# Mixture-of-experts kernel with routed tiles: depth of the tile ring buffers (RING from 8 to 16)

A Trainium2 kernel in raw Bass, reviewed for correctness before it was run.

## The reference

~~~python
import numpy as np
import jax
import jax.numpy as jnp
def _softmax(x, axis=-1):
    return jax.nn.softmax(x, axis=axis)
def _gelu(x):
    return jax.nn.gelu(x, approximate=True)
def _silu(x):
    return jax.nn.silu(x)
def _sigmoid(x):
    return jax.nn.sigmoid(x)
def _layernorm(x, axis=-1, eps=1e-05):
    m = jnp.mean(x, axis=axis, keepdims=True)
    v = jnp.var(x, axis=axis, keepdims=True)
    return (x - m) / jnp.sqrt(v + eps)
def _scatter_add(tgt, idx, src, axis=0):
    return tgt.at[idx].add(src)
def _segment_sum(src, seg, n):
    return jax.ops.segment_sum(src, seg, n)
kernel_name = 'mk_cond_seq_d1_seqx_r8_09b598'
def setup_inputs(seed: int=0):
    np.random.seed(seed)
    _w = jnp.asarray
    def _rec_inputs():
        import jax
        import jax.numpy as jnp
        _rk = jax.random.key(seed)
        x = -0.0002928 + 1 * jax.random.normal(jax.random.fold_in(_rk, 1), (128, 32, 128), jnp.float32)
        _lenS = 32 - jax.random.randint(jax.random.fold_in(_rk, 7), (128,), 0, max(1, 32 // 4) + 1, jnp.int32)
        _lenS2 = 32 - jax.random.randint(jax.random.fold_in(_rk, 8), (128,), 0, max(1, 32 // 4) + 1, jnp.int32)
        itok_B_6_14 = jax.random.randint(jax.random.fold_in(_rk, 11), (128,), 6, 15, jnp.int32)
        return (x, itok_B_6_14)
    x, itok_B_6_14 = _rec_inputs()
    def _L0_cond_setup():
        import jax, jax.numpy as jnp
        import numpy as np
        D = 128
        E = 8
        FF = 512
        TOPK = 2
        S = 32
        SE = 64
        SH = 128
        B, T = (2, 256)
        def _forward(x, subject_ids, ln_g, ln_b, subj_emb, hyp_w1, hyp_b1, hyp_w2, hyp_b2, sty_w1, sty_b1, sty_w2, sty_b2, router_w, exp_w1, exp_b1, exp_w2, exp_b2):
            mu = x.mean(-1, keepdims=True)
            var = x.var(-1, keepdims=True)
            h = (x - mu) * jax.lax.rsqrt(var + 1e-05) * ln_g + ln_b
            m_t = h.mean(1, keepdims=True)
            v_t = h.var(1, keepdims=True)
            h_norm = (h - m_t) * jax.lax.rsqrt(v_t + 1e-08)
            se = subj_emb[subject_ids]
            hyp = jax.nn.relu(se @ hyp_w1 + hyp_b1) @ hyp_w2 + hyp_b2
            sty = jax.nn.relu(hyp @ sty_w1 + sty_b1) @ sty_w2 + sty_b2
            gamma, beta = jnp.split(sty, 2, axis=-1)
            gamma = jax.nn.softplus(gamma) + 1e-08
            h = h_norm * gamma[:, None, :] + beta[:, None, :]
            h_flat = h.reshape(-1, D)
            probs = jax.nn.softmax(h_flat @ router_w, axis=-1)
            gates, idx = jax.lax.top_k(probs, TOPK)
            gates = gates / gates.sum(-1, keepdims=True)
            N = h_flat.shape[0]
            combine = jnp.zeros((N, E), h_flat.dtype).at[jnp.arange(N)[:, None], idx].add(gates)
            hid = jax.nn.relu(jnp.einsum('nd,edf->nef', h_flat, exp_w1) + exp_b1)
            eout = jnp.einsum('nef,efd->ned', hid, exp_w2) + exp_b2
            y = jnp.einsum('ned,ne->nd', eout, combine)
            return x + y.reshape(x.shape)
        key = jax.random.key(seed)
        ks = jax.random.split(key, 16)
        n = lambda k, sh, s=0.02: jax.random.normal(k, sh, dtype=jnp.float32) * s
        return {'x': jax.random.normal(ks[0], (B, T, D), dtype=jnp.float32), 'subject_ids': jax.random.randint(ks[1], (B,), 0, S), 'ln_g': jnp.ones((D,), jnp.float32), 'ln_b': jnp.zeros((D,), jnp.float32), 'subj_emb': n(ks[2], (S, SE)), 'hyp_w1': n(ks[3], (SE, SH), 1.0 / np.sqrt(SE)), 'hyp_b1': jnp.zeros((SH,), jnp.float32), 'hyp_w2': n(ks[4], (SH, SH), 1.0 / np.sqrt(SH)), 'hyp_b2': jnp.zeros((SH,), jnp.float32), 'sty_w1': n(ks[5], (SH, SH // 2), 1.0 / np.sqrt(SH)), 'sty_b1': jnp.zeros((SH // 2,), jnp.float32), 'sty_w2': n(ks[6], (SH // 2, 2 * D), 1.0 / np.sqrt(SH // 2)), 'sty_b2': jnp.zeros((2 * D,), jnp.float32), 'router_w': n(ks[7], (D, E), 1.0 / np.sqrt(D)), 'exp_w1': n(ks[8], (E, D, FF), 1.0 / np.sqrt(D)), 'exp_b1': jnp.zeros((E, FF), jnp.float32), 'exp_w2': n(ks[9], (E, FF, D), 1.0 / np.sqrt(FF)), 'exp_b2': jnp.zeros((E, D), jnp.float32)}
    _L0_cond_all = _L0_cond_setup()
    _L0_cond_in = {k: v for k, v in _L0_cond_all.items() if k in ('ln_g', 'ln_b', 'subj_emb', 'hyp_w1', 'hyp_b1', 'hyp_w2', 'hyp_b2', 'sty_w1', 'sty_b1', 'sty_w2', 'sty_b2', 'router_w', 'exp_w1', 'exp_b1', 'exp_w2', 'exp_b2')}
    del _L0_cond_all
    return {'x': x, 'itok_B_6_14': itok_B_6_14, 'L0_cond_ln_g': _L0_cond_in['ln_g'], 'L0_cond_ln_b': _L0_cond_in['ln_b'], 'L0_cond_subj_emb': _L0_cond_in['subj_emb'], 'L0_cond_hyp_w1': _L0_cond_in['hyp_w1'], 'L0_cond_hyp_b1': _L0_cond_in['hyp_b1'], 'L0_cond_hyp_w2': _L0_cond_in['hyp_w2'], 'L0_cond_hyp_b2': _L0_cond_in['hyp_b2'], 'L0_cond_sty_w1': _L0_cond_in['sty_w1'], 'L0_cond_sty_b1': _L0_cond_in['sty_b1'], 'L0_cond_sty_w2': _L0_cond_in['sty_w2'], 'L0_cond_sty_b2': _L0_cond_in['sty_b2'], 'L0_cond_router_w': _L0_cond_in['router_w'], 'L0_cond_exp_w1': _L0_cond_in['exp_w1'], 'L0_cond_exp_b1': _L0_cond_in['exp_b1'], 'L0_cond_exp_w2': _L0_cond_in['exp_w2'], 'L0_cond_exp_b2': _L0_cond_in['exp_b2']}
def reference(x, itok_B_6_14, L0_cond_ln_g, L0_cond_ln_b, L0_cond_subj_emb, L0_cond_hyp_w1, L0_cond_hyp_b1, L0_cond_hyp_w2, L0_cond_hyp_b2, L0_cond_sty_w1, L0_cond_sty_b1, L0_cond_sty_w2, L0_cond_sty_b2, L0_cond_router_w, L0_cond_exp_w1, L0_cond_exp_b1, L0_cond_exp_w2, L0_cond_exp_b2):
    import jax
    import jax.numpy as jnp
    def _L0_cond_ref(x, subject_ids, ln_g, ln_b, subj_emb, hyp_w1, hyp_b1, hyp_w2, hyp_b2, sty_w1, sty_b1, sty_w2, sty_b2, router_w, exp_w1, exp_b1, exp_w2, exp_b2):
        import jax, jax.numpy as jnp
        import numpy as np
        D = 128
        E = 8
        FF = 512
        TOPK = 2
        S = 32
        SE = 64
        SH = 128
        B, T = (2, 256)
        def _forward(x, subject_ids, ln_g, ln_b, subj_emb, hyp_w1, hyp_b1, hyp_w2, hyp_b2, sty_w1, sty_b1, sty_w2, sty_b2, router_w, exp_w1, exp_b1, exp_w2, exp_b2):
            mu = x.mean(-1, keepdims=True)
            var = x.var(-1, keepdims=True)
            h = (x - mu) * jax.lax.rsqrt(var + 1e-05) * ln_g + ln_b
            m_t = h.mean(1, keepdims=True)
            v_t = h.var(1, keepdims=True)
            h_norm = (h - m_t) * jax.lax.rsqrt(v_t + 1e-08)
            se = subj_emb[subject_ids]
            hyp = jax.nn.relu(se @ hyp_w1 + hyp_b1) @ hyp_w2 + hyp_b2
            sty = jax.nn.relu(hyp @ sty_w1 + sty_b1) @ sty_w2 + sty_b2
            gamma, beta = jnp.split(sty, 2, axis=-1)
            gamma = jax.nn.softplus(gamma) + 1e-08
            h = h_norm * gamma[:, None, :] + beta[:, None, :]
            h_flat = h.reshape(-1, D)
            probs = jax.nn.softmax(h_flat @ router_w, axis=-1)
            gates, idx = jax.lax.top_k(probs, TOPK)
            gates = gates / gates.sum(-1, keepdims=True)
            N = h_flat.shape[0]
            combine = jnp.zeros((N, E), h_flat.dtype).at[jnp.arange(N)[:, None], idx].add(gates)
            hid = jax.nn.relu(jnp.einsum('nd,edf->nef', h_flat, exp_w1) + exp_b1)
            eout = jnp.einsum('nef,efd->ned', hid, exp_w2) + exp_b2
            y = jnp.einsum('ned,ne->nd', eout, combine)
            return x + y.reshape(x.shape)
        return _forward(x, subject_ids, ln_g, ln_b, subj_emb, hyp_w1, hyp_b1, hyp_w2, hyp_b2, sty_w1, sty_b1, sty_w2, sty_b2, router_w, exp_w1, exp_b1, exp_w2, exp_b2)
    x = _L0_cond_ref(x, itok_B_6_14, L0_cond_ln_g, L0_cond_ln_b, L0_cond_subj_emb, L0_cond_hyp_w1, L0_cond_hyp_b1, L0_cond_hyp_w2, L0_cond_hyp_b2, L0_cond_sty_w1, L0_cond_sty_b1, L0_cond_sty_w2, L0_cond_sty_b2, L0_cond_router_w, L0_cond_exp_w1, L0_cond_exp_b1, L0_cond_exp_w2, L0_cond_exp_b2)
    return x
_drawn_inputs = setup_inputs
def setup_inputs(seed=0):
    import zlib
    import numpy as np
    out = dict(_drawn_inputs(seed))
    spreads = {'L0_cond_ln_g': (1.0, 0.2),
     'L0_cond_ln_b': (0.0, 0.1),
     'L0_cond_hyp_b1': (0.0, 0.1),
     'L0_cond_hyp_b2': (0.0, 0.1),
     'L0_cond_sty_b1': (0.0, 0.1),
     'L0_cond_sty_b2': (0.0, 0.1),
     'L0_cond_exp_b1': (0.0, 0.1),
     'L0_cond_exp_b2': (0.0, 0.1)}
    factors = {}
    for name, (base, spread) in spreads.items():
        noise = np.random.default_rng([zlib.crc32(name.encode()), seed]).standard_normal(out[name].shape)
        drawn = base * np.exp(spread * noise) if base else spread * noise
        out[name] = jnp.asarray(drawn.astype(out[name].dtype))
    for name, factor in factors.items():
        out[name] = (out[name] * factor).astype(out[name].dtype)
    return out
~~~

## The kernel before

This version passed the check below.

~~~python
import concourse.bass as bass
from concourse import mybir
from contextlib import ExitStack
B, T, D = 128, 32, 128
E, FF = 8, 512
SE, SH, S2 = 64, 128, 64
P = 128
FC = FF // P
TOPK = 2
GROUP_T = (12, 20)
GROUPS = len(GROUP_T)
T0 = (0, 12, 32)
LOAD_T = 8
CHUNK = 4
NCH = T // CHUNK
ROW = D + 2
MIN_TILES = [TOPK * n * B // P for n in GROUP_T]
TILES = [m + E - 1 for m in MIN_TILES]
NT = sum(TILES)
REGION = [n * B + P for n in GROUP_T]
GROUP_ROWS = [E * r + (E - 1) * P for r in REGION]
GROUP_AT = [0, GROUP_ROWS[0]]
TABLE_ROWS = sum(GROUP_ROWS)
AHEAD = 10
SPREAD = TILES[0] - 6
MEAN_PE, VAR_PE = 5, 5
NOWHERE = 1 << 20
RING = 8
EPS_LN, EPS_IN, EPS_SP = 1e-5, 1e-8, 1e-8
BIG = 1e30
def later(i, n):
    return i >= n if isinstance(i, int) else True
def is_tile(i):
    return 0 <= i < NT if isinstance(i, int) else True
def each_tile(eng, n_tiles, step):
    for k in range(RING):
        step(0, k)
    with eng.Fori(1, NT // RING, 1) as turn:
        for k in range(RING):
            step(turn, k)
    for i in range(NT // RING * RING, n_tiles):
        step(i // RING, i % RING)
def conditional_moe_kernel(nc, x, ids, ln_g, ln_b, subj_emb, hyp_w1, hyp_b1, hyp_w2, hyp_b2,
                           sty_w1, sty_b1, sty_w2, sty_b2, router_w, exp_w1, exp_b1, exp_w2, exp_b2, out):
    fp32, i32 = mybir.dt.float32, mybir.dt.int32
    ALU, ACT, AX = mybir.AluOpType, mybir.ActivationFunctionType, mybir.AxisListType
    ctx = ExitStack()
    with ctx:
        def sb(name, shape, dt=fp32):
            return ctx.enter_context(nc.sbuf_tensor(name, shape, dt))
        def sem(name):
            return ctx.enter_context(nc.semaphore(name))
        rows = nc.dram_tensor("rows", [TABLE_ROWS, ROW], fp32, kind="Internal").ap()
        results = nc.dram_tensor("results", [TOPK * B * T, D], fp32, kind="Internal").ap()
        X = sb("X", [P, T, D])
        Z = sb("Z", [P, T, D])
        Q = sb("Q", [P, T, D])
        H = sb("H", [P, T, ROW])
        W1 = sb("W1", [P, E * FF])
        W2 = sb("W2", [P, E * FC * D])
        b1raw = sb("b1raw", [E * FC, P])
        B1 = sb("B1", [P, E * FC])
        B2 = sb("B2", [P, E * D])
        ident = sb("ident", [P, P])
        lower = sb("lower", [P, P])
        ones = sb("ones", [P, max(GROUP_T) * E])
        filling = sb("filling", [P, ROW])
        idx = sb("idx", [P, 1], i32)
        se = sb("se", [P, SE])
        seT = sb("seT", [SE, P])
        hyp1T = sb("hyp1T", [SH, P])
        hyp2T = sb("hyp2T", [SH, P])
        sty1T = sb("sty1T", [S2, P])
        w_hyp1 = sb("w_hyp1", [SE, SH])
        w_hyp2 = sb("w_hyp2", [SH, SH])
        w_sty1 = sb("w_sty1", [SH, S2])
        w_sty2 = sb("w_sty2", [S2, 2 * D])
        b_hyp1 = sb("b_hyp1", [SH, 1])
        b_hyp2 = sb("b_hyp2", [SH, 1])
        b_sty1 = sb("b_sty1", [S2, 1])
        b_sty2 = sb("b_sty2", [1, 2 * D])
        w_router = sb("w_router", [D, E])
        gB = sb("gB", [P, D])
        bB = sb("bB", [P, D])
        stats = sb("stats", [P, T, 6])
        st = sb("st", [P, 6, T])
        gam = sb("gam", [P, 4, D])
        co = sb("co", [P, 10, D])
        mk = sb("mk", [P, TOPK, T * E])
        rt = sb("rt", [P, 6, T * E])
        rs = sb("rs", [P, 12, T])
        gate = sb("gate", [P, TOPK, T])
        tie = sb("tie", [P, E])
        tie_i = sb("tie_i", [P, E], i32)
        both = sb("both", [P, E * T])
        scan = sb("scan", [P, GROUPS + E * T])
        cnt = sb("cnt", [P, 4, GROUPS * E])
        first = sb("first", [P, GROUPS * E])
        first_i = sb("first_i", [P, GROUPS * E], i32)
        place = sb("place", [P, TOPK, T], i32)
        tt = sb("tt", [1, 6, GROUPS * E])
        tt_i = sb("tt_i", [1, 2, GROUPS * E], i32)
        tw = sb("tw", [1, 2, max(TILES) * E])
        at = sb("at", [1, max(TILES)])
        at_i = sb("at_i", [1, max(TILES)], i32)
        tn = sb("tn", [1, 4, max(TILES)])
        row_of = sb("row_of", [1, NT], i32)
        bias_of = sb("bias_of", [1, NT], i32)
        expert_of = sb("expert_of", [1, NT], i32)
        fill_at = sb("fill_at", [1, GROUPS * E], i32)
        tile_in = sb("tile_in", [P, RING, ROW])
        hT = sb("hT", [P, 2, P])
        w1_tile = sb("w1_tile", [P, 2, FF])
        hid = sb("hid", [P, 2, FC, P])
        y = sb("y", [P, RING, D])
        ps = ctx.enter_context(nc.psum_tensor("ps", [P, 8, 512], fp32))
        pSeT, pHyp1, pHyp2, pSty1 = ps[0:SE, 0, 0:P], ps[0:SH, 0, P:2 * P], ps[0:SH, 0, 2 * P:3 * P], ps[0:S2, 0, 3 * P:4 * P]
        pSty = ps[:, 1, 0:2 * D]
        pMean, pVar = ps[:, 2, :], ps[:, 3, :]
        pLogit = ps[:, 1, 2 * D:2 * D + T * E]
        pCount = ps[:, 0, 0:2 * GROUPS * E]
        pHT = [ps[:, 4 + n, :] for n in range(4)]
        pHid = [ps[:, 2 * n:2 * n + 2, 0:2 * P].rearrange("p b (c r) -> p b c r", r=P) for n in range(2)]
        pB1 = ps[:, 0, P:P + E * FC]
        pTile, pY = [ps[:, 4 + n, 0:P] for n in range(2)], [ps[:, 6 + n, 0:D] for n in range(2)]
        x_in = [sem(f"x_in{c}") for c in range(T // LOAD_T)]
        ids_in, se_in, style_in, norm_in = sem("ids_in"), sem("se_in"), sem("style_in"), sem("norm_in")
        w1_in, w2_in, b1_in, b2_in = sem("w1_in"), sem("w2_in"), sem("b1_in"), sem("b2_in")
        ident_ready, consts = sem("ident_ready"), sem("consts")
        pool_step, dve_step, act_step = sem("pool_step"), sem("dve_step"), sem("act_step")
        seT_ps, seT_sb, hyp1_ps, hyp1_sb, hyp2_ps, hyp2_sb, sty1_ps, sty1_sb, sty_ps = (
            sem(n) for n in ("seT_ps", "seT_sb", "hyp1_ps", "hyp1_sb", "hyp2_ps", "hyp2_sb", "sty1_ps", "sty1_sb", "sty_ps"))
        gamma_ln = sem("gamma_ln")
        var_ready, sd_ready, rsd_ready, z_ready, z_act, mean_ps = (
            sem(n) for n in ("var_ready", "sd_ready", "rsd_ready", "z_ready", "z_act", "mean_ps"))
        zc_ready, sq_ready, var_ps, vt_ready, sdt_ready = (
            sem(n) for n in ("zc_ready", "sq_ready", "var_ps", "vt_ready", "sdt_ready"))
        h_ready, hT_ps, hT_sb, logit_ps = sem("h_ready"), sem("hT_ps"), sem("hT_sb"), sem("logit_ps")
        d_ready, exp_ready, runs_ready, count_ps = sem("d_ready"), sem("exp_ready"), sem("runs_ready"), sem("count_ps")
        second_ready = sem("second_ready")
        place_ready, gate_ready, fill_ready, tiles_ready = (
            sem(n) for n in ("place_ready", "gate_ready", "fill_ready", "tiles_ready"))
        b1_ps, b1_sb = sem("b1_ps"), sem("b1_sb")
        sent = [[sem(f"sent{c}_{k}") for k in range(TOPK)] for c in range(NCH)]
        filled = [sem(f"filled{g}") for g in range(GROUPS)]
        loaded = [sem(f"loaded{n}") for n in range(RING)]
        returned = [sem(f"returned{n}") for n in range(RING)]
        to_return = sem("to_return")
        tile_ps, tile_sb, hid_ps, hid_sb, y_ps, y_sum, y_sb = (
            sem(n) for n in ("tile_ps", "tile_sb", "hid_ps", "hid_sb", "y_ps", "y_sum", "y_sb"))
        to_bias = sem("to_bias")
        back_in = [[sem(f"back{c}_{k}") for k in range(TOPK)] for c in range(NCH)]
        sum_ready, out_early, out_ready, out_done = (
            sem(n) for n in ("sum_ready", "out_early", "out_ready", "out_done"))
        block = ctx.enter_context(nc.Block())
        def tiles_left(n):
            return 16 * n
        chunks_of = [range(T0[g] // CHUNK, T0[g + 1] // CHUNK) for g in range(GROUPS)]
        res = results.rearrange("(k b t) d -> k b t d", k=TOPK, b=B)
        @block.sync
        def _(sp):
            for c in range(T // LOAD_T):
                t = slice(c * LOAD_T, (c + 1) * LOAD_T)
                sp.dma_start(X[:, t, :], x[:, t, :]).then_inc(x_in[c], 16)
            sp.wait_ge(style_in, 16 * 8)
            sp.wait_ge(se_in, 16)
            sp.dma_start(W1[:, :].rearrange("d (e f) -> d e f", e=E), exp_w1.rearrange("e d f -> d e f")).then_inc(w1_in, 16)
            sp.dma_start(b1raw[:, :], exp_b1.rearrange("e (c p) -> (e c) p", p=P)).then_inc(b1_in, 16)
            sp.dma_start(B2[:, :], exp_b2.rearrange("(a e) d -> a (e d)", a=1).to_broadcast([P, E * D])).then_inc(b2_in, 16)
            sp.dma_start(W2[:, :].rearrange("p (n d) -> p n d", d=D), exp_w2.rearrange("e (c p) d -> p (e c) d", p=P)).then_inc(w2_in, 16)
            sp.wait_ge(consts, 1)
            for g in range(GROUPS):
                r = GROUP_AT[g] + E * REGION[g]
                sp.dma_start(rows[r:r + (E - 1) * P, :].rearrange("(n p) w -> p n w", p=P),
                             filling[:, :].rearrange("p (a w) -> p a w", a=1).to_broadcast([P, E - 1, ROW])).then_inc(filled[g], 16)
            def fill(g):
                sp.wait_ge(fill_ready, g + 1)
                for e in range(E):
                    j = g * E + e
                    r = sp.value_load(fill_at[0:1, j:j + 1], min_val=0, max_val=TABLE_ROWS - P)
                    sp.dma_start(rows[bass.ds(r, P), :], filling[:, :]).then_inc(filled[g], 16)
            fill(0)
            fill(1)
            def load(turn, k):
                i = turn * RING + k
                r = sp.value_load(row_of[0:1, bass.ds(i, 1)], min_val=0, max_val=TABLE_ROWS - P)
                if later(turn, 1):
                    sp.wait_ge(returned[k], tiles_left(turn))
                sp.dma_start(tile_in[:, k, :], rows[bass.ds(r, P), :]).then_inc(loaded[k], 16)
            def loads(first, last):
                lo, hi = max(-(-first // RING), 1), last // RING
                for i in range(first, min(lo * RING, last)):
                    load(i // RING, i % RING)
                if hi > lo:
                    with sp.Fori(lo, hi, 1) as turn:
                        for k in range(RING):
                            load(turn, k)
                for i in range(max(hi, lo) * RING, last):
                    load(i // RING, i % RING)
            def group_written(g):
                for c in chunks_of[g]:
                    for k in range(TOPK):
                        sp.wait_ge(sent[c][k], 16 * CHUNK)
                sp.wait_ge(filled[g], 16 * (E + 1))
            def results_back(g):
                for c in chunks_of[g]:
                    t = slice(c * CHUNK, (c + 1) * CHUNK)
                    sp.dma_start(Z[:, t, :], res[0][:, t, :]).then_inc(back_in[c][0], 16)
                    sp.dma_start(Q[:, t, :], res[1][:, t, :]).then_inc(back_in[c][1], 16)
            def put_out(c):
                t = slice(c * CHUNK, (c + 1) * CHUNK)
                sp.dma_start(out[:, t, :], X[:, t, :]).then_inc(out_done, 16)
            sp.wait_ge(tiles_ready, 1)
            group_written(0)
            loads(0, TILES[0])
            sp.wait_ge(tiles_ready, 2)
            group_written(1)
            early = NT // RING * RING - 2 * RING
            loads(TILES[0], early)
            for n in range(RING):
                sp.wait_ge(returned[n], tiles_left(len(range(n, TILES[0], RING))))
            results_back(0)
            loads(early, NT)
            for n, c in enumerate(chunks_of[0]):
                sp.wait_ge(out_early, n + 1)
                put_out(c)
            for n in range(RING):
                sp.wait_ge(returned[n], tiles_left(len(range(n, NT, RING))))
            results_back(1)
            for n, c in enumerate(chunks_of[1]):
                sp.wait_ge(out_ready, n + 1)
                put_out(c)
            sp.wait_ge(out_done, 16 * NCH)
        @block.gpsimd
        def _(pool):
            steps = [0]
            def settle(ins):
                steps[0] += 1
                ins.then_inc(pool_step, 1)
                pool.wait_ge(pool_step, steps[0])
            settle(pool.memset(ident[:, :], 0.0))
            pool.affine_select(out=ident[:, :], in_=ident[:, :], compare_op=ALU.not_equal, fill=1.0,
                               base=0, pattern=[[-1, P]], channel_multiplier=1).then_inc(ident_ready, 1)
            pool.memset(ones[:, :], 1.0).then_inc(ident_ready, 1)
            pool.wait_ge(ids_in, 16)
            pool.indirect_dma_start(out=se[:, :], out_offset=None, in_=subj_emb[:, :],
                                    in_offset=bass.IndirectOffsetOnAxis(ap=idx[:, 0:1], axis=0)).then_inc(se_in, 16)
            pool.memset(lower[:, :], 1.0)
            pool.memset(scan[:, :], 0.0)
            settle(pool.memset(filling[:, :], 0.0))
            pool.iota(filling[:, D + 1:D + 2].bitcast(i32), [[0, 1]], base=NOWHERE, channel_multiplier=0)
            pool.affine_select(out=lower[:, :], in_=lower[:, :], compare_op=ALU.is_gt, fill=0.0,
                               base=0, pattern=[[1, P]], channel_multiplier=-1)
            pool.iota(at_i[:, :], [[P, max(TILES)]], base=0, channel_multiplier=0)
            for g in range(GROUPS):
                pool.iota(first_i[:, g * E:(g + 1) * E], [[REGION[g], E]], base=GROUP_AT[g] - 1, channel_multiplier=0)
            settle(pool.iota(tie_i[:, :], [[-1, E]], base=E, channel_multiplier=0))
            pool.tensor_copy(at[:, :], at_i[:, :])
            pool.tensor_copy(first[:, :], first_i[:, :])
            pool.tensor_copy(tie[:, :], tie_i[:, :]).then_inc(consts, 1)
            settle(pool.iota(H[:, :, D + 1:D + 2].bitcast(i32), [[1, T], [0, 1]], base=0, channel_multiplier=T))
            def send(t, k):
                pool.indirect_dma_start(out=rows[:, :], out_offset=bass.IndirectOffsetOnAxis(ap=place[:, k, t:t + 1], axis=0),
                                        in_=H[:, t, :], in_offset=None).then_inc(sent[t // CHUNK][k], 16)
            def turn_over(c):
                pool.wait_ge(sent[c][0], 16 * CHUNK)
                t = slice(c * CHUNK, (c + 1) * CHUNK)
                pool.iota(H[:, t, D + 1:D + 2].bitcast(i32), [[1, CHUNK], [0, 1]], base=B * T + c * CHUNK, channel_multiplier=T)
                settle(pool.tensor_copy(H[:, t, D:D + 1], gate[:, 1, t].rearrange("p (t a) -> p t a", a=1)))
            def sends(g, which):
                n = GROUP_T[g]
                for s in which:
                    k, t = s // n, T0[g] + s % n
                    if s == 0:
                        pool.wait_ge(h_ready, T0[g + 1] // CHUNK)
                        pool.wait_ge(place_ready, 2 * g + 2)
                        pool.wait_ge(gate_ready, g + 1)
                    if k == 1 and t % CHUNK == 0:
                        turn_over(t // CHUNK)
                    send(t, k)
            limit = pool.to_reg(TOPK * B * T - 1)
            def give_back(turn, k):
                i = turn * RING + k
                pool.wait_ge(y_sb, i + 1)
                if not isinstance(i, int):
                    pool.sem_inc(to_return, 1)
                pool.indirect_dma_start(out=results[:, :],
                                        out_offset=bass.IndirectOffsetOnAxis(ap=tile_in[:, k, D + 1:D + 2].bitcast(i32), axis=0),
                                        in_=y[:, k, :], in_offset=None,
                                        bounds_check=limit, oob_is_err=False).then_inc(returned[k], 16)
            sends(0, range(TOPK * GROUP_T[0]))
            sends(1, range(AHEAD))
            left = TOPK * GROUP_T[1] - AHEAD
            for i in range(TILES[0]):
                give_back(i // RING, i % RING)
                done, now = (left * min(a, SPREAD) // SPREAD for a in (i, i + 1))
                sends(1, range(AHEAD + done, AHEAD + now))
            for i in range(TILES[0], -(-TILES[0] // RING) * RING):
                give_back(i // RING, i % RING)
            last_turns = (NT // RING - 1) * RING
            with pool.Fori(-(-TILES[0] // RING), NT // RING - 1, 1) as turn:
                for k in range(RING):
                    give_back(turn, k)
            for i in range(last_turns, NT):
                give_back(i // RING, i % RING)
                n, which = divmod(i - last_turns - 4, 2)
                if 0 <= n < len(chunks_of[0]):
                    c = chunks_of[0][n]
                    t = slice(c * CHUNK, (c + 1) * CHUNK)
                    if which == 0:
                        pool.wait_ge(back_in[c][0], 16)
                        pool.wait_ge(back_in[c][1], 16)
                        settle(pool.tensor_tensor(Z[:, t, :], Z[:, t, :], Q[:, t, :], ALU.add))
                    else:
                        pool.tensor_tensor(X[:, t, :], X[:, t, :], Z[:, t, :], ALU.add).then_inc(out_early, 1)
        @block.scalar
        def _(act):
            act.dma_start(idx[:, :], ids.rearrange("(b a) -> b a", a=1)).then_inc(ids_in, 16)
            act.dma_start(w_hyp1[:, :], hyp_w1).then_inc(style_in, 16)
            act.dma_start(w_hyp2[:, :], hyp_w2).then_inc(style_in, 16)
            act.dma_start(w_sty1[:, :], sty_w1).then_inc(style_in, 16)
            act.dma_start(w_sty2[:, :], sty_w2).then_inc(style_in, 16)
            act.dma_start(b_hyp1[:, :], hyp_b1.rearrange("(b a) -> b a", a=1)).then_inc(style_in, 16)
            act.dma_start(b_hyp2[:, :], hyp_b2.rearrange("(b a) -> b a", a=1)).then_inc(style_in, 16)
            act.dma_start(b_sty1[:, :], sty_b1.rearrange("(b a) -> b a", a=1)).then_inc(style_in, 16)
            act.dma_start(b_sty2[:, :], sty_b2.rearrange("(a b) -> a b", a=1)).then_inc(style_in, 16)
            act.dma_start(w_router[:, :], router_w).then_inc(norm_in, 16)
            act.dma_start(gB[:, :], ln_g.rearrange("(a b) -> a b", a=1).to_broadcast([P, D])).then_inc(norm_in, 16)
            act.dma_start(bB[:, :], ln_b.rearrange("(a b) -> a b", a=1).to_broadcast([P, D])).then_inc(norm_in, 16)
            def layer_sd(c):
                t = slice(c * LOAD_T, (c + 1) * LOAD_T)
                act.wait_ge(var_ready, c + 1)
                act.activation(st[:, 2, t], st[:, 1, t], ACT.Sqrt).then_inc(sd_ready, 1)
            def layer_norm(c):
                act.wait_ge(rsd_ready, c + 1)
                for t in range(c * LOAD_T + LOAD_T // 2, (c + 1) * LOAD_T):
                    last = act.activation(Z[:, t, :], X[:, t, :], ACT.Identity, scale=st[:, 3, t:t + 1], bias=st[:, 5, t:t + 1])
                last.then_inc(z_act, 1)
            layer_sd(0)
            act.wait_ge(style_in, 16 * 8)
            act.wait_ge(hyp1_ps, 1)
            act.activation(hyp1T[:, :], pHyp1, ACT.Relu, bias=b_hyp1[:, :]).then_inc(hyp1_sb, 1)
            layer_sd(1)
            layer_norm(0)
            act.wait_ge(hyp2_ps, 1)
            act.activation(hyp2T[:, :], pHyp2, ACT.Identity, bias=b_hyp2[:, :]).then_inc(hyp2_sb, 1)
            layer_sd(2)
            layer_norm(1)
            act.wait_ge(sty1_ps, 1)
            act.activation(sty1T[:, :], pSty1, ACT.Relu, bias=b_sty1[:, :]).then_inc(sty1_sb, 1)
            layer_sd(3)
            layer_norm(2)
            layer_norm(3)
            act.wait_ge(sty_ps, 1)
            act.activation(gam[:, 0, :], pSty[:, 0:D], ACT.Abs).then_inc(act_step, 1)
            act.wait_ge(act_step, 1)
            act.activation(gam[:, 1, :], gam[:, 0, :], ACT.Exp, scale=-1.0).then_inc(act_step, 1)
            act.wait_ge(act_step, 2)
            act.activation(gam[:, 2, :], gam[:, 1, :], ACT.Ln, bias=1.0).then_inc(gamma_ln, 1)
            for n in range(NCH):
                act.wait_ge(zc_ready, n + 1)
                act.activation(Q[:, 4 * n:4 * n + 4, :], Q[:, 4 * n:4 * n + 4, :], ACT.Square).then_inc(sq_ready, 1)
            act.wait_ge(vt_ready, 1)
            act.activation(co[:, 3, :], co[:, 2, :], ACT.Sqrt).then_inc(sdt_ready, 1)
            def turned_out(g):
                for n in chunks_of[g]:
                    act.wait_ge(hT_ps, n + 1)
                    act.activation(Q[:, 4 * n:4 * n + 4, :], pHT[n % 4].rearrange("p (t d) -> p t d", d=P), ACT.Copy).then_inc(hT_sb, 1)
            def exponentials(g):
                te = slice(T0[g] * E, T0[g + 1] * E)
                t = slice(T0[g], T0[g + 1])
                act.wait_ge(d_ready, g + 1)
                act.activation(rt[:, 1, te], rt[:, 0, te], ACT.Exp)
                act.wait_ge(second_ready, g + 1)
                act.activation(rs[:, 8, t], rs[:, 2, t], ACT.Exp).then_inc(exp_ready, 1)
            act.wait_ge(var_ps, 1)
            act.wait_ge(vt_ready, 1)
            act.wait_ge(b1_ps, 1)
            act.activation(B1[:, :], pB1, ACT.Copy).then_inc(b1_sb, 1)
            turned_out(0)
            exponentials(0)
            turned_out(1)
            exponentials(1)
            act.wait_ge(tiles_ready, GROUPS)
            act.wait_ge(b1_sb, 1)
            def step(turn, k):
                i = turn * RING + k
                if is_tile(i - 1):
                    b = act.value_load(bias_of[0:1, bass.ds(i - 1, 1)], min_val=0, max_val=(E - 1) * FC)
                    if later(i, 3):
                        act.wait_ge(y_ps, i - 2)
                    for c in range(FC):
                        if c % 2 == 0:
                            act.wait_ge(hid_ps, 2 * i - 1 + c // 2)
                            act.sem_inc(to_bias, 1)
                        last = act.activation(hid[:, (k - 1) % 2, c, :], pHid[(k - 1) % 2][:, c // 2, c % 2, :], ACT.Relu, bias=B1[:, bass.ds(b + c, 1)])
                    last.then_inc(hid_sb, 1)
                if is_tile(i - 3):
                    m = (k - 3) % RING
                    act.wait_ge(y_sum, i - 2)
                    act.activation(y[:, m, :], y[:, m, :], ACT.Copy, scale=tile_in[:, m, D:D + 1]).then_inc(y_sb, 1)
            each_tile(act, NT + 3, step)
        @block.vector
        def _(dve):
            steps = [0]
            def settle(ins):
                steps[0] += 1
                ins.then_inc(dve_step, 1)
                dve.wait_ge(dve_step, steps[0])
            def over_t(ap, n):
                return ap.rearrange("p (a d) -> p a d", a=1).to_broadcast([P, n, D])
            def over_e(ap, n):
                return ap.rearrange("p (t a) -> p t a", a=1).to_broadcast([P, n, E])
            V = nc.vector
            MEAN, VAR, SD, RSD, TMP, MRSD = range(6)
            def layer_stats(c):
                dve.wait_ge(x_in[c], 16)
                for t in range(c * LOAD_T, (c + 1) * LOAD_T):
                    last = V.bn_stats(stats[:, t, :], X[:, t, :])
                settle(last)
                t = slice(c * LOAD_T, (c + 1) * LOAD_T)
                me, mo, ve, vo = (stats[:, t, n] for n in (1, 4, 2, 5))
                V.tensor_tensor(st[:, MEAN, t], me, mo, ALU.add)
                V.tensor_tensor(st[:, VAR, t], ve, vo, ALU.add)
                settle(V.tensor_tensor(st[:, TMP, t], me, mo, ALU.subtract))
                V.tensor_scalar(st[:, MEAN, t], st[:, MEAN, t], 0.5, None, ALU.mult)
                V.tensor_scalar(st[:, VAR, t], st[:, VAR, t], 1.0 / D, EPS_LN, ALU.mult, ALU.add)
                settle(V.scalar_tensor_tensor(st[:, TMP, t], st[:, TMP, t], 0.25, st[:, TMP, t], ALU.mult, ALU.mult))
                V.tensor_tensor(st[:, VAR, t], st[:, VAR, t], st[:, TMP, t], ALU.add).then_inc(var_ready, 1)
            def layer_norm(c):
                t = slice(c * LOAD_T, (c + 1) * LOAD_T)
                dve.wait_ge(sd_ready, c + 1)
                settle(V.reciprocal(st[:, RSD, t], st[:, SD, t]))
                V.scalar_tensor_tensor(st[:, MRSD, t], st[:, MEAN, t], -1.0, st[:, RSD, t], ALU.mult, ALU.mult).then_inc(rsd_ready, 1)
                for t in range(c * LOAD_T, c * LOAD_T + LOAD_T // 2):
                    last = V.tensor_scalar(Z[:, t, :], X[:, t, :], st[:, MEAN, t:t + 1], st[:, RSD, t:t + 1], ALU.subtract, ALU.mult)
                last.then_inc(z_ready, 1)
            for c in range(T // LOAD_T + 1):
                if c < T // LOAD_T:
                    layer_stats(c)
                if c == 0:
                    dve.wait_ge(seT_ps, 1)
                    V.tensor_copy(seT[:, :], pSeT).then_inc(seT_sb, 1)
                if c >= 1:
                    layer_norm(c - 1)
            MZ, VZ, VT, SDT, RT, GG, MT, G2, A, C = range(10)
            dve.wait_ge(norm_in, 16 * 3)
            V.tensor_tensor(co[:, G2, :], gB[:, :], gB[:, :], ALU.mult)
            dve.wait_ge(z_act, T // LOAD_T)
            dve.wait_ge(z_ready, T // LOAD_T)
            V.tensor_reduce(co[:, RT, :], Z[:, 4 * MEAN_PE:, :].rearrange("p t d -> p d t"), AX.X, ALU.add)
            dve.wait_ge(mean_ps, 1)
            settle(V.tensor_reduce(co[:, MZ, :], pMean.rearrange("p (t d) -> p d t", d=D), AX.X, ALU.add))
            settle(V.tensor_tensor(co[:, MZ, :], co[:, MZ, :], co[:, RT, :], ALU.add))
            settle(V.tensor_scalar(co[:, MZ, :], co[:, MZ, :], 1.0 / T, None, ALU.mult))
            for n in range(NCH):
                V.tensor_tensor(Q[:, 4 * n:4 * n + 4, :], Z[:, 4 * n:4 * n + 4, :], over_t(co[:, MZ, :], 4), ALU.subtract).then_inc(zc_ready, 1)
            dve.wait_ge(gamma_ln, 1)
            settle(V.scalar_tensor_tensor(gam[:, 3, :], pSty[:, 0:D], 0.0, gam[:, 2, :], ALU.max, ALU.add))
            settle(V.tensor_scalar(gam[:, 3, :], gam[:, 3, :], EPS_SP, None, ALU.add))
            V.tensor_tensor(co[:, GG, :], gB[:, :], gam[:, 3, :], ALU.mult)
            settle(V.tensor_tensor(co[:, MT, :], co[:, MZ, :], gB[:, :], ALU.mult))
            settle(V.tensor_tensor(co[:, MT, :], co[:, MT, :], bB[:, :], ALU.add))
            settle(V.tensor_tensor(co[:, MT, :], bB[:, :], co[:, MT, :], ALU.subtract))
            V.tensor_tensor(co[:, MT, :], co[:, MT, :], gam[:, 3, :], ALU.mult)
            dve.wait_ge(sq_ready, NCH)
            V.tensor_reduce(co[:, RT, :], Q[:, 4 * VAR_PE:, :].rearrange("p t d -> p d t"), AX.X, ALU.add)
            dve.wait_ge(var_ps, 1)
            settle(V.tensor_reduce(co[:, VZ, :], pVar.rearrange("p (t d) -> p d t", d=D), AX.X, ALU.add))
            settle(V.tensor_tensor(co[:, VZ, :], co[:, VZ, :], co[:, RT, :], ALU.add))
            settle(V.scalar_tensor_tensor(co[:, VT, :], co[:, VZ, :], 1.0 / T, co[:, G2, :], ALU.mult, ALU.mult))
            V.tensor_scalar(co[:, VT, :], co[:, VT, :], EPS_IN, None, ALU.add).then_inc(vt_ready, 1)
            dve.wait_ge(sdt_ready, 1)
            settle(V.reciprocal(co[:, RT, :], co[:, SDT, :]))
            V.tensor_tensor(co[:, A, :], co[:, GG, :], co[:, RT, :], ALU.mult)
            settle(V.tensor_tensor(co[:, C, :], co[:, MT, :], co[:, RT, :], ALU.mult))
            settle(V.tensor_tensor(co[:, C, :], co[:, C, :], pSty[:, D:2 * D], ALU.add))
            def make_h(n):
                t = slice(4 * n, 4 * n + 4)
                settle(V.tensor_tensor(H[:, t, 0:D], Z[:, t, :], over_t(co[:, A, :], 4), ALU.mult))
                V.tensor_tensor(H[:, t, 0:D], H[:, t, 0:D], over_t(co[:, C, :], 4), ALU.add).then_inc(h_ready, 1)
            D0, EX, S0, D1, GE, S1 = range(6)
            def route(g):
                n, ts = GROUP_T[g], slice(T0[g], T0[g + 1])
                cols = slice(T0[g] * E, T0[g + 1] * E)
                te = lambda ap: ap[:, cols].rearrange("p (t e) -> p t e", e=E)
                e_t = lambda ap: ap.rearrange("p (e t) -> p t e", e=E)
                tie_bc = tie[:, :].rearrange("p (a e) -> p a e", a=1).to_broadcast([P, n, E])
                J = slice(g * E, (g + 1) * E)
                dve.wait_ge(logit_ps, g + 1)
                settle(V.tensor_reduce(rs[:, 0, ts], te(pLogit), AX.X, ALU.max))
                V.tensor_tensor(te(rt[:, D0, :]), te(pLogit), over_e(rs[:, 0, ts], n), ALU.subtract).then_inc(d_ready, 1)
                dve.wait_ge(d_ready, g + 1)
                settle(V.scalar_tensor_tensor(te(rt[:, S0, :]), te(rt[:, D0, :]), 0.0, tie_bc, ALU.is_ge, ALU.mult))
                settle(V.tensor_reduce(rs[:, 1, ts], te(rt[:, S0, :]), AX.X, ALU.max))
                settle(V.tensor_tensor(te(mk[:, 0, :]), te(rt[:, S0, :]), over_e(rs[:, 1, ts], n), ALU.is_equal))
                settle(V.scalar_tensor_tensor(rt[:, D1, cols], mk[:, 0, cols], -BIG, rt[:, D0, cols], ALU.mult, ALU.add))
                V.tensor_reduce(rs[:, 2, ts], te(rt[:, D1, :]), AX.X, ALU.max).then_inc(second_ready, 1)
                dve.wait_ge(second_ready, g + 1)
                settle(V.tensor_tensor(te(rt[:, GE, :]), te(rt[:, D1, :]), over_e(rs[:, 2, ts], n), ALU.is_ge))
                settle(V.tensor_tensor(te(rt[:, GE, :]), te(rt[:, GE, :]), tie_bc, ALU.mult))
                settle(V.tensor_reduce(rs[:, 3, ts], te(rt[:, GE, :]), AX.X, ALU.max))
                settle(V.tensor_tensor(te(mk[:, 1, :]), te(rt[:, GE, :]), over_e(rs[:, 3, ts], n), ALU.is_equal))
                both_g = both[:, cols]
                s0 = g + T0[g] * E
                scan_g = scan[:, s0 + 1:s0 + 1 + n * E]
                settle(V.tensor_tensor(e_t(both_g), te(mk[:, 0, :]), te(mk[:, 1, :]), ALU.add))
                settle(V.tensor_tensor_scan(scan_g, ones[:, 0:n * E], both_g, 0.0, ALU.mult, ALU.add))
                ends, starts = scan[:, s0 + n:s0 + n * E + 1:n], scan[:, s0:s0 + n * (E - 1) + 1:n]
                V.tensor_tensor(cnt[:, 0, J], ends, starts, ALU.subtract).then_inc(runs_ready, 1)
                V.tensor_tensor(cnt[:, 1, J], first[:, J], starts, ALU.subtract)
                dve.wait_ge(exp_ready, g + 1)
                settle(V.tensor_reduce(rs[:, 4, ts], te(rt[:, EX, :]), AX.X, ALU.add))
                settle(V.reciprocal(rs[:, 5, ts], rs[:, 4, ts]))
                settle(V.tensor_tensor(rs[:, 6, ts], rs[:, 8, ts], rs[:, 5, ts], ALU.mult))
                settle(V.tensor_tensor(rs[:, 7, ts], rs[:, 5, ts], rs[:, 6, ts], ALU.add))
                dve.wait_ge(count_ps, g + 1)
                V.tensor_tensor(cnt[:, 2, J], cnt[:, 1, J], pCount[:, J], ALU.add)
                settle(V.reciprocal(rs[:, 9, ts], rs[:, 7, ts]))
                V.tensor_tensor(gate[:, 1, ts], rs[:, 6, ts], rs[:, 9, ts], ALU.mult)
                V.tensor_tensor(H[:, ts, D], rs[:, 5, ts], rs[:, 9, ts], ALU.mult).then_inc(gate_ready, 1)
                settle(V.tensor_tensor(both_g.rearrange("p (j t) -> p j t", t=n), scan_g.rearrange("p (j t) -> p j t", t=n),
                                       cnt[:, 2, J].rearrange("p (j a) -> p j a", a=1).to_broadcast([P, E, n]), ALU.add))
                V.tensor_tensor(te(rt[:, S0, :]), e_t(both_g), te(mk[:, 0, :]), ALU.mult)
                settle(V.tensor_tensor(te(rt[:, S1, :]), e_t(both_g), te(mk[:, 1, :]), ALU.mult))
                V.tensor_reduce(rs[:, 10, ts], te(rt[:, S0, :]), AX.X, ALU.add)
                settle(V.tensor_reduce(rs[:, 11, ts], te(rt[:, S1, :]), AX.X, ALU.add))
                V.tensor_copy(place[:, 0, ts], rs[:, 10, ts]).then_inc(place_ready, 1)
                V.tensor_copy(place[:, 1, ts], rs[:, 11, ts]).then_inc(place_ready, 1)
            def list_tiles(g):
                J = slice(g * E, (g + 1) * E)
                total = pCount[0:1, GROUPS * E + g * E:GROUPS * E + (g + 1) * E]
                settle(V.scalar_tensor_tensor(tt[:, 5, J], first[0:1, J], 1.0, total, ALU.add, ALU.add))
                V.tensor_copy(fill_at[:, J], tt[:, 5, J]).then_inc(fill_ready, 1)
                settle(V.tensor_scalar(tt[:, 0, J], total, float(P - 1), None, ALU.add))
                settle(V.tensor_copy(tt_i[:, 0, J], tt[:, 0, J]))
                settle(V.tensor_scalar(tt_i[:, 1, J], tt_i[:, 0, J], P.bit_length() - 1, P.bit_length() - 1,
                                       ALU.logical_shift_right, ALU.logical_shift_left))
                settle(V.tensor_copy(tt[:, 2, J], tt_i[:, 1, J]))
                V.tensor_scalar(tt[:, 4, J], tt[:, 2, J], -1.0, float(REGION[g]), ALU.mult, ALU.add)
                settle(V.tensor_tensor_scan(tt[:, 3, J], ones[0:1, 0:E], tt[:, 2, J], 0.0, ALU.mult, ALU.add))
                z = slice(g * E + E - 1, g * E + E)
                settle(V.scalar_tensor_tensor(tt[:, 4, z], tt[:, 3, z], float(-P * MIN_TILES[g]), tt[:, 4, z], ALU.add, ALU.add))
                m = TILES[g]
                ie = lambda ap: ap[:, 0:m * E].rearrange("p (i e) -> p i e", e=E)
                per_tile = at[:, 0:m].rearrange("p (i a) -> p i a", a=1).to_broadcast([1, m, E])
                per_expert = lambda a: tt[:, a, J].rearrange("p (a e) -> p a e", a=1).to_broadcast([1, m, E])
                settle(V.tensor_tensor(ie(tw[:, 0, :]), per_tile, per_expert(3), ALU.is_ge))
                settle(V.tensor_tensor(ie(tw[:, 1, :]), ie(tw[:, 0, :]), per_expert(4), ALU.mult))
                V.tensor_reduce(tn[:, 0, 0:m], ie(tw[:, 0, :]), AX.X, ALU.add)
                settle(V.tensor_reduce(tn[:, 1, 0:m], ie(tw[:, 1, :]), AX.X, ALU.add))
                tiles = slice(sum(TILES[:g]), sum(TILES[:g + 1]))
                V.tensor_scalar(tn[:, 2, 0:m], tn[:, 0, 0:m], float(E - 1), float(FF), ALU.min, ALU.mult)
                settle(V.scalar_tensor_tensor(tn[:, 3, 0:m], tn[:, 1, 0:m], float(GROUP_AT[g]), at[:, 0:m], ALU.add, ALU.add))
                V.tensor_scalar(bias_of[:, tiles], tn[:, 2, 0:m], float(FC) / FF, None, ALU.mult)
                V.tensor_scalar(expert_of[:, tiles], tn[:, 2, 0:m], 1.0, None, ALU.mult)
                V.tensor_copy(row_of[:, tiles], tn[:, 3, 0:m]).then_inc(tiles_ready, 1)
                dve.wait_ge(tiles_ready, g + 1)
            dve.wait_ge(consts, 1)
            ahead = T0[1] // CHUNK + 2
            for n in range(ahead):
                make_h(n)
            route(0)
            for n in range(ahead, NCH):
                make_h(n)
            list_tiles(0)
            route(1)
            list_tiles(1)
            dve.wait_ge(w1_in, 16)
            dve.wait_ge(b2_in, 16)
            def step(turn, k):
                i = turn * RING + k
                if is_tile(i):
                    w = dve.value_load(expert_of[0:1, bass.ds(i, 1)], min_val=0, max_val=(E - 1) * FF)
                    dve.wait_ge(tile_ps, i + 1)
                    if later(i, 2):
                        dve.wait_ge(hid_ps, 2 * i - 2)
                    V.tensor_copy(hT[:, k % 2, :], pTile[k % 2])
                    V.tensor_copy(w1_tile[:, k % 2, :], W1[:, bass.ds(w, FF)]).then_inc(tile_sb, 1)
                if is_tile(i - 2):
                    m = (k - 2) % RING
                    w = dve.value_load(expert_of[0:1, bass.ds(i - 2, 1)], min_val=0, max_val=(E - 1) * FF)
                    dve.wait_ge(y_ps, i - 1)
                    V.tensor_tensor(y[:, m, :], pY[m % 2], B2[:, bass.ds(w // FC, D)], ALU.add).then_inc(y_sum, 1)
            each_tile(dve, NT + 2, step)
            for c in chunks_of[1]:
                t = slice(c * CHUNK, (c + 1) * CHUNK)
                dve.wait_ge(back_in[c][0], 16)
                dve.wait_ge(back_in[c][1], 16)
                settle(V.tensor_tensor(Z[:, t, :], Z[:, t, :], Q[:, t, :], ALU.add))
                V.tensor_tensor(X[:, t, :], X[:, t, :], Z[:, t, :], ALU.add).then_inc(out_ready, 1)
        @block.tensor
        def _(pe):
            mm = nc.tensor.matmul
            pe.wait_ge(ident_ready, 2)
            pe.wait_ge(se_in, 16)
            nc.tensor.transpose(pSeT, se[:, :], ident[:, :]).then_inc(seT_ps, 1)
            pe.wait_ge(style_in, 16 * 8)
            pe.wait_ge(seT_sb, 1)
            mm(pHyp1, w_hyp1[:, :], seT[:, :], start=True, stop=True).then_inc(hyp1_ps, 1)
            def sum_z(n):
                pe.wait_ge(z_act if n % 2 else z_ready, n // 2 + 1)
                return mm(pMean, ident[:, :], Z[:, 4 * n:4 * n + 4, :].rearrange("p t d -> p (t d)"), start=(n == 0), stop=(n == MEAN_PE - 1))
            pe.wait_ge(hyp1_sb, 1)
            mm(pHyp2, w_hyp2[:, :], hyp1T[:, :], start=True, stop=True).then_inc(hyp2_ps, 1)
            sum_z(0)
            pe.wait_ge(hyp2_sb, 1)
            mm(pSty1, w_sty1[:, :], hyp2T[:, :], start=True, stop=True).then_inc(sty1_ps, 1)
            for n in range(1, MEAN_PE):
                last = sum_z(n)
            last.then_inc(mean_ps, 1)
            pe.wait_ge(sty1_sb, 1)
            mm(pSty, sty1T[:, :], w_sty2[:, :], start=True, stop=False)
            mm(pSty, ones[0:1, 0:P], b_sty2[:, :], start=False, stop=True).then_inc(sty_ps, 1)
            for n in range(VAR_PE):
                pe.wait_ge(sq_ready, n + 1)
                last = mm(pVar, ident[:, :], Q[:, 4 * n:4 * n + 4, :].rearrange("p t d -> p (t d)"), start=(n == 0), stop=(n == VAR_PE - 1))
            last.then_inc(var_ps, 1)
            pe.wait_ge(b1_in, 16)
            nc.tensor.transpose(pB1, b1raw[:, :], ident[0:E * FC, 0:E * FC]).then_inc(b1_ps, 1)
            def turn_h(n):
                pe.wait_ge(h_ready, n + 1)
                if n >= 4:
                    pe.wait_ge(hT_sb, n - 3)
                for a in range(4):
                    last = nc.tensor.transpose(pHT[n % 4][:, a * P:(a + 1) * P], H[:, 4 * n + a, 0:D], ident[:, :])
                last.then_inc(hT_ps, 1)
            def logits(n):
                pe.wait_ge(hT_sb, n + 1)
                for t in range(4 * n, 4 * n + 4):
                    last = mm(pLogit[:, t * E:(t + 1) * E], Q[:, t, :], w_router[:, :], start=True, stop=True)
                return last
            pe.wait_ge(consts, 1)
            pe.wait_ge(b1_sb, 1)
            def counts(g):
                pe.wait_ge(runs_ready, g + 1)
                mm(pCount[:, g * E:(g + 1) * E], lower[:, :], cnt[:, 0, g * E:(g + 1) * E], start=True, stop=True)
                mm(pCount[:, (GROUPS + g) * E:(GROUPS + g + 1) * E], ones[:, 0:P], cnt[:, 0, g * E:(g + 1) * E],
                   start=True, stop=True).then_inc(count_ps, 1)
            pe.wait_ge(norm_in, 16 * 3)
            for g in range(GROUPS):
                for n in chunks_of[g]:
                    turn_h(n)
                    if n > chunks_of[g][0]:
                        logits(n - 1)
                logits(chunks_of[g][-1]).then_inc(logit_ps, 1)
                counts(g)
            pe.wait_ge(tiles_ready, GROUPS)
            pe.wait_ge(hT_sb, NCH)
            pe.wait_ge(w2_in, 16)
            def weights_of(i):
                return pe.value_load(expert_of[0:1, bass.ds(i, 1)], min_val=0, max_val=(E - 1) * FF)
            def turn_rows(turn, k):
                i = turn * RING + k
                if later(i, 2):
                    pe.wait_ge(tile_sb, i - 1)
                pe.wait_ge(loaded[k], 16 * (turn + 1))
                nc.tensor.transpose(pTile[k % 2], tile_in[:, k, 0:D], ident[:, :]).then_inc(tile_ps, 1)
            def first_product(i, k):
                if later(i, 2):
                    pe.wait_ge(hid_sb, i - 1)
                pe.wait_ge(tile_sb, i + 1)
                for c in range(FC):
                    last = mm(pHid[k % 2][:, c // 2, c % 2, :], w1_tile[:, k % 2, c * P:(c + 1) * P], hT[:, k % 2, :], start=True, stop=True)
                    if c % 2 == 1:
                        last.then_inc(hid_ps, 1)
            def second_product(i, k, w):
                if later(i, 2):
                    pe.wait_ge(y_sum, i - 1)
                pe.wait_ge(hid_sb, i + 1)
                for c in range(FC):
                    last = mm(pY[k % 2], hid[:, k % 2, c, :], W2[:, bass.ds(w + c * D, D)], start=(c == 0), stop=(c == FC - 1))
                last.then_inc(y_ps, 1)
            def step(turn, k):
                i = turn * RING + k
                if is_tile(i):
                    turn_rows(turn, k)
                if is_tile(i - 1):
                    first_product(i - 1, k - 1)
                if is_tile(i - 2):
                    second_product(i - 2, k - 2, weights_of(i - 2))
            each_tile(pe, NT + 2, step)
_INS = ['x', 'itok_B_6_14', 'L0_cond_ln_g', 'L0_cond_ln_b', 'L0_cond_subj_emb', 'L0_cond_hyp_w1', 'L0_cond_hyp_b1',
        'L0_cond_hyp_w2', 'L0_cond_hyp_b2', 'L0_cond_sty_w1', 'L0_cond_sty_b1', 'L0_cond_sty_w2', 'L0_cond_sty_b2',
        'L0_cond_router_w', 'L0_cond_exp_w1', 'L0_cond_exp_b1', 'L0_cond_exp_w2', 'L0_cond_exp_b2']
def kernel(**inputs):
    import numpy as _np
    import concourse.bacc as _bacc
    from concourse import mybir as _mybir
    from concourse.bass_utils import run_bass_kernel_spmd as _run
    nc = _bacc.Bacc("TRN2", target_bir_lowering=False, num_devices=1)
    arrays, args = {}, []
    for name in _INS:
        a = _np.ascontiguousarray(inputs[name])
        arrays[f"in_{name}_dram"] = a
        args.append(nc.dram_tensor(f"in_{name}_dram", a.shape, _mybir.dt.from_np(a.dtype), kind="ExternalInput").ap())
    args.append(nc.dram_tensor("out_0_dram", (B, T, D), _mybir.dt.float32, kind="ExternalOutput").ap())
    conditional_moe_kernel(nc, *args)
    r = _run(nc, [arrays], core_ids=[0])
    return r.results[0]["out_0_dram"]
~~~

## The change

The kernel normalises and styles the input, routes tokens in two groups to eight experts through a DRAM table, and runs 78 row tiles through a software pipeline across all engines. The change doubles the ring of `tile_in` and `y` buffers, with their `loaded` and `returned` semaphores, from 8 slots to 16. More tile loads and result scatters can then be in flight, so the pipeline is less exposed to DMA latency. All loop bounds and slot indices derive from `RING`, so they follow the constant.

~~~diff
--- before.py
+++ after.py
@@ -24,9 +24,9 @@
 AHEAD = 10
 SPREAD = TILES[0] - 6
 MEAN_PE, VAR_PE = 5, 5
 NOWHERE = 1 << 20
-RING = 8
+RING = 16
 EPS_LN, EPS_IN, EPS_SP = 1e-5, 1e-8, 1e-8
 BIG = 1e30
 def later(i, n):
     return i >= n if isinstance(i, int) else True
~~~

## The check

The check is the build for the chip, then a run in the instruction-level simulator with its race detector on. The run must end, and the outputs must be finite and agree with the reference within bounds. The ways it can end:

A. it passes
B. a data race: two accesses to the same memory (SBUF, PSUM or DRAM) that nothing orders, a PSUM bank conflict among them
C. a semaphore race: a wait that different increments can meet, or an increment or clear that is not ordered with a wait and can change what the wait sees
D. deadlock or hang: instructions wait on each other for ever, whether the build finds the cycle, the simulator stops, or the run times out
E. NaN or inf turns up in an output or on the way
F. wrong values: finite, but they differ from the reference by more than the check allows
G. a read of memory that was never written or still holds another tile's data, or an access out of bounds
H. the build refuses the kernel: no space, an operand or instruction that the hardware rules do not allow, or a check of the builder such as low-precision accumulation
I. the chip stops the program with an error

## The review, before the run

**Numbers.** `MIN_TILES` is 24 and 40, `TILES` is 31 and 47, `NT` is 78. With `RING = 16`, `each_tile` runs tiles 0..15 unrolled, turns 1..3 in the loop, then 64 onward. `NT // RING * RING` is 64, where it was 72.

**Space.** `tile_in` grows from 4160 to 8320 bytes per partition and `y` from 4096 to 8192. The SBUF tensors sum to about 165,000 bytes per partition. The Trainium skill's page on SBUF gives about 208 KiB usable, so this fits. Named semaphores rise from 116 to 132, below the 256 on the core, of which some are reserved. PSUM is untouched.

**Slot parity.** 16 is even, so `k % 2`, `(k - 1) % 2` and `m % 2` still follow the tile number. Negative `k - 1` and `k - 2` also wrap correctly.

**Slot reuse.** `load` waits `returned[k]` for `tiles_left(turn)` before overwriting `tile_in[:, k, :]`. `give_back(i)` follows `y_sb`, hence the transpose, the gate scale and the result. The next write of `y` in that slot is behind the same load. This is safe at either depth.

**Load ranges.**
- `loads(0, 31)`: tiles 0..15 as turn 0, no loop (`lo = hi = 1`), then 16..30 as turn 1.
- `early = NT // RING * RING - 2 * RING` is now 64 − 32 = 32. It was 72 − 16 = 56.
- `loads(31, 32)` therefore issues tile 31 only.
- `loads(32, 78)` covers the rest, with no gap or overlap.

**Group 1 table.** All group 1 sends are issued by the end of pool iteration 24. That needs `give_back(24)`, hence PE step 26, and tile 26 is loaded. `group_written(1)` passes and tile 31 is loaded.

**The wait after the early loads.** This deserves the least trust. Before `results_back(0)` the sync queue runs `sp.wait_ge(returned[n], tiles_left(len(range(n, TILES[0], RING))))`. For n = 14 the range is [14, 30], so it needs 32, meaning tile 30 has been scattered. At that point only tiles 0..31 have been requested.

What tile 30 needs:
- `give_back(30)` waits `y_sb >= 31`.
- ScalarE produces that at step 33. In that step it first handles tile 32, with `act.wait_ge(hid_ps, 2 * i - 1 + c // 2)` = 65. Tiles 0..31 give only 64.
- VectorE makes `y_sum` for tile 30 in step 32, after waiting `tile_ps >= 33` for tile 32.
- TensorE runs `second_product(30)` in step 32, after `turn_rows(2, 0)`. That waits `loaded[0] >= 16 * 3` = 48, which is the load of tile 32.

The load of tile 32 sits in `loads(early, NT)`, behind the wait on `returned[14]` in the same in-order sync queue. So sync waits for tile 30, and tile 30 waits for tile 32, which sync has not issued. No other engine loads `tile_in`, so nothing breaks the circle.

At `RING = 8` the early loads reached tile 55. Tile 30's return had tiles 31..55 behind it to push the pipeline. The margin was 25 tiles past the last group 0 tile. It is now one, and the pipeline skew needs two.

**Can something fail sooner?** The steps up to tile 31 keep their existing semaphore chains, and each `loaded` or `returned` semaphore has at most one DMA in flight. The pool loop becomes `Fori(2, 3)`, a single trip, which is legal. The later `back_in` waits at tiles 52..57 are never reached. Values and dtypes are unchanged, and the run stops before group 0's output chunks are sent.

Chances: A 2%, B 1%, C 1%, D 92%, E 0%, F 1%, G 1%, H 2%, I 0%.

Forecast: D

## The result

The version deadlocked.

~~~text
DeadlockException: Deadlock detected!
simulate(): machine quiescent with 7 timeline(s) still parked — deadlock:
  core 0 I-1712: parked on SemWait { wait: SyncWait { sync_type: semaphore, id: 210, ant_name: Some("y_sb"), wait_mode: sem_ge_imm, wait_value: Some(30), wait_reg: None }, receive_overhead_ns: 8 }
  core 0 I-2588: parked on SemWait { wait: SyncWait { sync_type: semaphore, id: 206, ant_name: Some("hid_ps"), wait_mode: sem_ge_reg, wait_value: None, wait_reg: Some("Activation_tmp_2585") }, receive_overhead_ns: 4 }
  core 0 I-6959: parked on DeviceAcquire { device: Engine { engine: PE, component: WAIT_STAGE }, role: OTHER, parts: DeviceParts { mask: 65535, mode: 0 } }
  core 0 I-6959: parked on SemWait { wait: SyncWait { sync_type: semaphore, id: 171, ant_name: Some("loaded0"), wait_mode: sem_ge_reg, wait_value: None, wait_reg: Some("PE_tmp_6956") }, receive_overhead_ns: 29 }
  core 0 I-6961: parked on DeviceAcquire { device: Engine { engine: PE, component: WAIT_STAGE }, role: OTHER, parts: DeviceParts { mask: 65535, mode: 0 } }
  core 0 I-790: parked on SemWait { wait: SyncWait { sync_type: semaphore, id: 200, ant_name: Some("returned13"), wait_mode: sem_ge_imm, wait_value: Some(32), wait_reg: None }, receive_overhead_ns: 0 }
  core 0 I-9029: parked on SemWait { wait: SyncWait { sync_type: semaphore, id: 204, ant_name: Some("tile_ps"), wait_mode: sem_ge_reg, wait_value: None, wait_reg: Some("DVE_tmp_4921") }, receive_overhead_ns: 11 }
  Core 0: PE waits for SP, SP waits for PL, PL waits for ACT, ACT waits for PE.
  The program has branches, so an instruction said to be still to come may never run.
  Core 0: PE is stuck at I-6959 (Matmult, kernel.py:658): loaded0 (Sem171) is 32 and must be >= 48. SP I-822 (DMACopy, kernel.py:189) would add 16, but comes 14 instructions after I-790, where SP is stuck; 1 more instruction would add to it.
  Core 0: SP is stuck at I-790 (EventSemaphore, just before kernel.py:208): returned13 (Sem200) is 16 and must be >= 32. PL I-1712 (DMACopy, kernel.py:287) would add 16, but PL is stuck at it; 3 more instructions would add to it.
  Core 0: PL is stuck at I-1712 (DMACopy, kernel.py:287): y_sb (Sem210) is 29 and must be >= 30. ACT I-2618 (Activation, kernel.py:401) adds 1 on each pass of its loop, and ACT is stuck in that loop at I-2588; 32 more instructions would add to it.
[cut]
~~~

## The repair

A later version passed the same check. Against the failing version:

~~~diff
--- before.py
+++ after.py
@@ -21,11 +21,11 @@
 GROUP_ROWS = [E * r + (E - 1) * P for r in REGION]
 GROUP_AT = [0, GROUP_ROWS[0]]
 TABLE_ROWS = sum(GROUP_ROWS)
-AHEAD = 10
+AHEAD = 16
 SPREAD = TILES[0] - 6
 MEAN_PE, VAR_PE = 5, 5
 NOWHERE = 1 << 20
-RING = 16
+RING = 12
 EPS_LN, EPS_IN, EPS_SP = 1e-5, 1e-8, 1e-8
 BIG = 1e30
 def later(i, n):
~~~

## Which parts matter

Each of these was run through the same check:

- only the part of the repair at lines 24 to 24 (from `AHEAD = 10`) of the failing version: deadlocked, as before
- only the part of the repair at lines 28 to 28 (from `RING = 16`) of the failing version: passed the check

## Why

**The fault.** The sync queue stops issuing loads at `early = NT // RING * RING - 2 * RING`, then waits for every group 0 tile to come back, then issues `results_back(0)`, and only then runs `loads(early, NT)`. `early` depends on `NT` and `RING`, but not on where group 0 ends. With `RING = 16` it is 64 − 32 = 32, so only tiles 0..31 are requested before the wait. Group 0 is tiles 0..30.

**How far ahead the pipeline reads.**
- Tile j is returned after ScalarE step j + 3, where `is_tile(i - 3)` writes `y_sb`.
- That step first handles tile j + 2, with `act.wait_ge(hid_ps, 2 * i - 1 + c // 2)`.
- TensorE makes the hidden product of tile j + 2 in its own step j + 3, after `turn_rows(turn, k)` for tile j + 3, which waits `loaded[k]`.

So returning tile j needs tile j + 3 loaded. Tile 28 needs tile 31, which is loaded. Tile 29 needs tile 32, which is not. Tile 30 would need tile 33.

**The tool's message, in order.**
- TensorE enters step 32 (turn 2, k = 0). `turn_rows` waits `loaded0` for 16 × 3 = 48 and finds 32. `first_product(31)` stands behind it, so `hid_ps` is at 62.
- ScalarE is in step 32. It waits for 63, a value taken from the code because the tool prints a register. `y_sb` stays at 29.
- The Pool queue is at `give_back(29)`, which waits `y_sb` for 30.
- The sync queue has passed `returned[0]` to `returned[12]`. It waits `returned13` for 32, the return of tile 29, and finds 16.
- The load of tile 32 is I-822, 14 instructions after I-790 where sync stands. The circle is TensorE, sync, Pool, ScalarE, TensorE. VectorE, parked on `tile_ps`, is a bystander.

**Why it passed at 8.** There `early` was 72 − 16 = 56, far past tile 33.

**The repair.** `RING = 12` gives 72 − 24 = 48, so tiles 31..47 are requested before the wait. The last group 0 tile, 30, needs tile 33, which now precedes the wait in the same queue. The edge from TensorE to the blocked part of sync is gone. This removes the cycle rather than hiding it from the check. The runs agree: the `RING` part alone passed.

`AHEAD = 16` changes how many group 1 sends go out before the first `give_back`, and so how the rest are spread over the later ones. It touches no edge of the circle, and alone it deadlocked as before.

The formula itself is left as it was, so another ring depth or group split could bring the fault back. From the code, avoiding this circle needs `early >= TILES[0] + 3`, here 34. Keeping `RING = 16` and raising `early` to 34 follows from this, but was not run. By the code a cutoff of 70 or more would close another circle at that depth: the load of tile 69 waits for the return of tile 53, and Pool waits `back_in` right after `give_back(52)`. The runs do not settle whether depth 16 would then pass, nor what `AHEAD = 16` does beyond this check.

## On a chip

The kernel would hang on a chip as well: the circle is made of semaphore waits in in-order queues, and the load that would break it is never issued. This rests on the code and on the Trainium skill's page on debugging hangs, which names an unsatisfiable set of semaphore waits as a cause; no chip run is shown.

## The review in hindsight

The forecast was right. The deciding step was putting the load of tile 32 behind the wait on the `returned` semaphores in the same sync queue, after computing `early` as 32.

The count inside that step is one tile off. The review worked on n = 14 and tile 30, and said ScalarE waits for 65 while "Tiles 0..31 give only 64". That assumes the hidden product of tile 31 is done. In TensorE's `step`, `turn_rows(turn, k)` stands before `first_product(i - 1, k - 1)`, so `first_product(31)` sits behind the blocked transpose and `hid_ps` is 62. ScalarE therefore stops a step earlier, and the wait sync meets first is n = 13, tile 29, as the tool shows.

For the same reason "the pipeline skew needs two" should be three: tile 30 needs tile 33. An `early` of 33, which the review's rule would accept, would by the code still hang (not run). The same slip in the `give_back(24)` line, which needs tile 27 rather than 26, is harmless because tiles up to 30 are loaded.

## What to carry to other kernels

When a constant such as a ring depth changes, recompute every issue cutoff derived from it, not only slot indices and space. Where one in-order queue waits for tile j to come back before issuing more loads, count how many later tiles the other engines must start before j is finished, taking the order of operations inside each step into account. Every one of those loads must stand before the wait in that queue. Here the lookahead was three tiles: a cutoff at 32 deadlocked, and one at 48 passed.
